# A change to a kernel

A Trainium2 kernel in raw Bass. Each change is traced through the code before it is run; then its result is given, and at the end why.

## The inputs

From the reference program:

~~~python
kernel_name = 'mk_seq_preln_d1_jaxref_r8_7d34bc'
_drawn_inputs = setup_inputs
def setup_inputs(seed: int=0):
    np.random.seed(seed)
    _w = jnp.asarray
    def _L0_attn_setup():
        import jax, jax.numpy as jnp
        import numpy as np
        key = jax.random.key(seed)
        k1, k2, k3 = jax.random.split(key, 3)
        N, S, D = (8, 256, 128)
        x = jax.random.normal(k1, (N, S, D), dtype=jnp.float32)
        std = np.sqrt(2.0 / D).astype(np.float32)
        w_lhs = jax.random.normal(k2, (1, 1, D), dtype=jnp.float32) * std
        w_rhs = jax.random.normal(k3, (1, 1, D), dtype=jnp.float32) * std
        return {'x': x, 'w_lhs': w_lhs, 'w_rhs': w_rhs}
    _L0_attn_in = _L0_attn_setup()
    def _L0_ffn_setup():
        import math
        import jax, jax.numpy as jnp
        import numpy as np
        TOP_K = 2
        _GELU_C = math.sqrt(2.0 / math.pi)
        def gelu_new(x):
            return 0.5 * x * (1.0 + jnp.tanh(_GELU_C * (x + 0.044715 * x * x * x)))
        key = jax.random.key(seed)
        ks = jax.random.split(key, 6)
        B, T, C, E, H = (2, 256, 128, 8, 512)
        s_in = 1.0 / math.sqrt(C)
        s_hid = 1.0 / math.sqrt(H)
        return {'x': jax.random.normal(ks[0], (B, T, C), dtype=jnp.float32), 'router_w': jax.random.normal(ks[1], (E, C), dtype=jnp.float32) * s_in, 'w_fc': jax.random.normal(ks[2], (E, C, H), dtype=jnp.float32) * s_in, 'b_fc': jax.random.normal(ks[3], (E, H), dtype=jnp.float32) * 0.02, 'w_proj': jax.random.normal(ks[4], (E, H, C), dtype=jnp.float32) * s_hid, 'b_proj': jax.random.normal(ks[5], (E, C), dtype=jnp.float32) * 0.02}
    _L0_ffn_in = _L0_ffn_setup()
    _d = {'L0_attn_x': _L0_attn_in['x'], 'L0_attn_w_lhs': _L0_attn_in['w_lhs'], 'L0_attn_w_rhs': _L0_attn_in['w_rhs'], 'L0_ffn_router_w': _L0_ffn_in['router_w'], 'L0_ffn_w_fc': _L0_ffn_in['w_fc'], 'L0_ffn_b_fc': _L0_ffn_in['b_fc'], 'L0_ffn_w_proj': _L0_ffn_in['w_proj'], 'L0_ffn_b_proj': _L0_ffn_in['b_proj']}
    _x0 = _d['L0_attn_x']
    _d['L0_attn_x'] = jax.random.normal(jax.random.fold_in(jax.random.key(seed), 1), (4, 1024, 128), dtype=_x0.dtype)
    del _x0
    return _d
def setup_inputs(seed=0):
    import zlib
    import numpy as np
    out = dict(_drawn_inputs(seed))
    spreads = {}
    factors = {'L0_ffn_b_fc': 6.116, 'L0_ffn_b_proj': 4.093}
    for name, (base, spread) in spreads.items():
        noise = np.random.default_rng([zlib.crc32(name.encode()), seed]).standard_normal(out[name].shape)
        drawn = base * np.exp(spread * noise) if base else spread * noise
        out[name] = jnp.asarray(drawn.astype(out[name].dtype))
    for name, factor in factors.items():
        out[name] = (out[name] * factor).astype(out[name].dtype)
    return out
~~~

## The kernel

This version passes the check below. Parts that the changes do not touch are left out, as marked.

~~~python
import math
from contextlib import ExitStack
import concourse.bass as bass
from concourse import mybir
P = 128
F32 = mybir.dt.float32
F32R = mybir.dt.float32r
F16 = mybir.dt.float16
U32 = mybir.dt.uint32
I32 = mybir.dt.int32
ALU = mybir.AluOpType
ACT = mybir.ActivationFunctionType
AX_X = mybir.AxisListType.X
RMAX = bass.bass_isa.ReduceOp.max
EPS = 1e-5
TOP = 2.0 ** 14
def preln_attention_moe(nc, x, w_lhs, w_rhs, router_wT, w_fc, b_fc, w_proj, b_proj, out):
    NT = x.shape[1]
    D = x.shape[2]
    E = router_wT.shape[1]
    HID = w_fc.shape[2]
    HC = HID // P
    B = 4
    BT = NT // B
    S = BT * P
    N = NT * P
    K = 2
    ROW = D + 2
    H = 2
    W = H * P
    NB = 8
    NTILES = -(-((K * N + E * (W - 1)) // W) // NB) * NB
    assert (K * 2 * S - E * (W - 1)) // W >= NB and (K * 3 * S - E * (W - 1)) // W >= 2 * NB
    GROUPS = [slice(0, NB), slice(NB, 2 * NB), slice(2 * NB, NTILES)]
    NH = 4
    NR = 2 * NB
    slots = nc.dram_tensor("slots", [E * N, ROW], F32, kind="Internal").ap()
    SPARE = K * N + E * W
    results = nc.dram_tensor("results", [SPARE + NTILES * W, D], F32, kind="Internal").ap()
    assert D == P and NT % (B * 8) == 0 and E == 8
    with ExitStack() as ctx:
        def sb(name, shape, dt):
            return ctx.enter_context(nc.sbuf_tensor(name, shape, dt))
        def sem(name):
            return ctx.enter_context(nc.semaphore(name))
        TU = BT // 2
        UNITS = 2 * B
        HALF = TU * P
        AUG = D + 1 + E
        RING = 12
        assert HALF == 512 and TU == 4
        res = sb("res", [P, NT, D], F32)
        h_all = sb("h_all", [P, 2 * BT * AUG], F32)
# ... lines 54 to 121 left out
        before = sb("before", [P, P], F16)
# ... lines 123 to 127 left out
        tiles_i = sb("tiles_i", [P, E], I32)
        tiles = sb("tiles", [P, E], F32)
        ends = [sb(f"ends{i}", [P, E], F32) for i in range(4)]
        last_row = sb("last_row", [P, E], F32)
# ... lines 132 to 160 left out
        bank = [ctx.enter_context(nc.psum_tensor(f"bank{i}", [P, 512], F32)) for i in range(2)]
        sc_ps = ctx.enter_context(nc.psum_tensor("sc_ps", [P, 4, 512], F32))
        av_ps = ctx.enter_context(nc.psum_tensor("av_ps", [P, 2, 512], F32))
        att = av_ps[:, :, :].rearrange("p a (t c) -> p (a t) c", t=2)
        def rank_at(b):
            return bank[1][:, 0:(BT + 1) * E] if b + 1 < B else av_ps[:, 1, 256:256 + (BT + 1) * E]
        x0_in = sem("x0_in")
        x_in = [sem(f"x_in{i}") for i in range(B)]
# ... lines 169 to 183 left out
        h_turned = sem("h_turned")
        hThi_made = sem("hThi_made")
# ... lines 186 to 189 left out
        rwhi_made = sem("rwhi_made")
        rwlo_made = sem("rwlo_made")
        hrw_made = sem("hrw_made")
        hrw_kept = sem("hrw_kept")
        xlogits_made = sem("xlogits_made")
        scored = sem("scored")
# ... lines 196 to 201 left out
        rows_spread = sem("rows_spread")
        again_shifted = sem("again_shifted")
        shifted = sem("shifted")
        exp_made = sem("exp_made")
        av_done = sem("av_done")
        inv_made = sem("inv_made")
# ... lines 208 to 218 left out
        h2lo_made = sem("h2lo_made")
        route_chain = sem("route_chain")
        gap_made = sem("gap_made")
        gate_exp = sem("gate_exp")
        taken_made = sem("taken_made")
        ranked = sem("ranked")
        ranks_made = sem("ranks_made")
        ranks_kept = sem("ranks_kept")
        slots_made = sem("slots_made")
        meta_made = sem("meta_made")
        peak_made = sem("peak_made")
        peaks_made = sem("peaks_made")
        scales_made = sem("scales_made")
        dve_chain = sem("dve_chain")
        waited_apart = sem("waited_apart")
        w_scaled = sem("w_scaled")
        w_split = sem("w_split")
        empty_made = sem("empty_made")
        emptied = sem("emptied")
        dispatched = [sem(f"dispatched{a}") for a in range(2)]
        table_made = sem("table_made")
        xs_in = [sem(f"xs_in{a}") for a in range(NB)]
        xT_made = sem("xT_made")
        first_turned = sem("first_turned")
        stepped = sem("stepped")
        gelu_done = sem("gelu_done")
        biased_made = sem("biased_made")
        gated_made = sem("gated_made")
        row_made = sem("row_made")
        returned = [sem(f"returned{a}") for a in range(NR)]
        results_in = [sem(f"results_in{b}") for b in range(B)]
        summed = sem("summed")
        added = sem("added")
        stored = sem("stored")
        block = ctx.enter_context(nc.Block())
        N_CONSTS = 22
        FIRST = [(r, c) for r in range(TU) for c in range(2)]
        SECOND = [(4, 0), (5, 0), (4, 1), (6, 0), (5, 1), (7, 0), (6, 1), (7, 1)]
        BLOCKS = FIRST + SECOND
        MAXES = len(FIRST) + len(SECOND)
        EXPS = 2 * BT
        def kept(r):
            return sc_ps[:, r % TU, :]
        def block_bank(n):
            r, c = BLOCKS[n]
            if n < len(FIRST):
                return kept(r) if c == 0 else bank[r % 2][:, :]
            return bank[(r + 1) % 2][:, :] if c == 0 else kept(r)
        def exp_source(n):
            if n < BT:
                return bank[(n // 2 + 1) % 2][:, :] if n % 2 else kept(n // 2)
            return kept(n - BT) if n < BT + TU else again[:, n - BT - TU, :]
        def exp_rows(n):
            if n < BT:
                return (n // 2, TU + n // 2)[n % 2]
            return (n - TU, n - BT - TU)[n >= BT + TU]
        SCORED_WITH = {9: 2, 11: 4, 13: 6}
        SCORED = [n for n in range(MAXES) if n not in SCORED_WITH]
        SHIFTS = BT + TU
        GROUP = 4
        def scored_at(b, n):
            return len(SCORED) * b + SCORED.index(n) + 1
        def shifted_at(b, n):
            return SHIFTS * b + n + 1
        def attended_at(m):
            return m // GROUP + 1
        def maxed_at(b, n):
            return MAXES * b + n + 1
        def exp_at(b, n):
            return EXPS * b + n + 1
        def token_tile(u, t):
            return u * TU + t
        PIECES = BT
        def piece(i):
            return raw_fc[:, i * HID:(i + 1) * HID], wfc_hi[:, i, :], wfc_lo[:, i, :]
        def over(ap, n):
            return ap.unsqueeze(1).to_broadcast([P, n, E])
        def per(ap, n):
            return ap.unsqueeze(2).to_broadcast([P, n, E])
        def make_table(eng, link, settle, group, parts=(0, 1)):
            of = GROUPS[group]
            last_group = group + 1 == len(GROUPS)
            n = of.stop - of.start
            k_, e_, row, last = tile_id[:, of], of_expert[:, of], tile_row[:, of], tile_last[:, of]
            if 0 in parts:
                link(eng.tensor_tensor(count[:, :], next_slot[:, :], region[:, :], ALU.subtract))
                yield
                settle()
                link(eng.tensor_scalar(tiles[:, :], count[:, :], float(W - 1) if last_group else 0.0, None, ALU.add))
                yield
                settle()
                link(eng.tensor_copy(tiles_i[:, :], tiles[:, :]))
                yield
                settle()
                link(eng.tensor_scalar(tiles_i[:, :], tiles_i[:, :], W.bit_length() - 1, None, ALU.logical_shift_right))
                yield
                settle()
                link(eng.tensor_copy(tiles[:, :], tiles_i[:, :]))
                yield
                settle()
                if group == 0:
                    link(eng.tensor_copy(ends[0][:, :], tiles[:, :]))
                    yield
                    settle()
                else:
                    link(eng.tensor_tensor(ends[0][:, :], tiles[:, :], used[:, :], ALU.subtract))
                    yield
                    settle()
                link(eng.tensor_scalar(last_row[:, :], count[:, :], float(-W), 0.0, ALU.add, ALU.max))
                yield
                settle()
                for i in range(3):
                    w = 1 << i
                    eng.tensor_copy(ends[i + 1][:, 0:w], ends[i][:, 0:w])
                    link(eng.tensor_tensor(ends[i + 1][:, w:E], ends[i][:, w:E], ends[i][:, 0:E - w], ALU.add))
                    yield
                    settle()
                link(eng.tensor_tensor(first[:, :], ends[3][:, :], ends[0][:, :], ALU.subtract))
                yield
                settle()
            if 1 in parts:
                link(eng.tensor_tensor(past[:, of, :], per(k_, n), over(ends[3][:, :], n), ALU.is_ge))
                yield
                settle()
                if group == 0:
                    link(eng.tensor_scalar(offset[:, :], first[:, :], float(-W), None, ALU.mult))
                    yield
                    settle()
                else:
                    link(eng.tensor_tensor(offset[:, :], used[:, :], first[:, :], ALU.subtract))
                    yield
# ... lines 350 to 410 left out
                if not last_group:
# ... lines 412 to 417 left out
                    if group == 0:
                        link(eng.tensor_tensor(used[:, :], taken_now[:, :], offset[:, :], ALU.subtract))
                    else:
                        link(eng.tensor_tensor(taken_now[:, :], taken_now[:, :], offset[:, :], ALU.subtract))
                        yield
# ... lines 423 to 427 left out
        def wait_apart(eng, sem, value):
            eng.wait_ge(sem, value)
            eng.sem_inc(waited_apart, 1)
        def later(i, least=1):
            return not isinstance(i, int) or i >= least
        def run_tiles(eng, load_experts, step, lag, ahead, between):
            for group in range(2):
# ... lines 435 to 452 left out
        def run_each_tile(load_experts, step, lag, between):
            for k in range(NTILES):
                if k in (NB, 2 * NB):
                    between(k // NB)
                if k % NB == 0:
                    load_experts(k)
                step(k, k % NB)
            load_experts(NTILES)
            for k in range(NTILES, NTILES + lag):
                step(k, k % NB)
        DIGIT = E.bit_length() - 1
        def no_experts(first):
            pass
        def expert_loader(engine, of):
            def load_digits(turn):
                return engine.value_load(turn_experts[0:1, bass.ds(turn, 1)], min_val=0, max_val=E ** NB - 1)
            def load_experts(first):
                if isinstance(first, int) and first == NTILES:
                    of.update({-3: of[NB - 3], -2: of[NB - 2], -1: of[NB - 1]})
                    return
                turn = first // NB
                if isinstance(first, int) and first == 0:
                    digits = {0: load_digits(turn)}
                else:
                    digits = {-1: load_digits(turn - 1), 0: load_digits(turn)}
                for place in range(-3 if -1 in digits else 0, NB):
                    of[place] = (digits[place // NB] >> (DIGIT * (place % NB))) & (E - 1)
            return load_experts
        def up_ps(a, c):
            return sc_ps[:, 2 * (a % 2) + c // 2, (c % 2) * W:(c % 2 + 1) * W]
        def tile_there(k):
            return not isinstance(k, int) or 0 <= k < NTILES
        def up_at(k):
            return k + 1
        def turned_at(k):
            return k - 1 if not isinstance(k, int) else max(k - 1, 1)
        def down_at(k):
            return k + 4
        @block.sync
        def _(sp):
# ... lines 493 to 507 left out
            def more_dispatched(group):
                sp.wait_ge(dispatched[group - 1], 16 * K * 2 * BT)
                sp.wait_ge(table_made, group + 1)
            def load(k, a):
                start = sp.value_load(tile_start[0:1, bass.ds(k, 1)], min_val=0, max_val=E * N - W)
                if later(k, NB):
                    if isinstance(k, int) and k < NB + 3:
                        sp.wait_ge(stepped, turned_at(k - NB))
                    sp.wait_ge(row_made, k - NB + 2)
                sp.dma_start(xs[a], slots[bass.ds(start, W), :].rearrange("(p h) r -> p h r", h=H)).then_inc(xs_in[a], 16)
# ... lines 518 to 529 left out
        def _(pool):
# ... lines 531 to 589 left out
            def low_part(i):
                raw, hi, lo = piece(i)
                pool.wait_ge(w_scaled, i + 1)
                pool.tensor_tensor(lo, raw, hi, ALU.subtract).then_inc(w_split, 1)
            EMPTY_PIECES = -(-E * H * ROW // HID)
            def clear_empty():
                pool.wait_ge(w_split, EMPTY_PIECES)
                pool.memset(empty, 0.0).then_inc(empty_made, 1)
                pool.wait_ge(empty_made, 1)
                pool.iota(empty[:, :, :, D], pattern=[[W, E], [1, H]], base=K * N, channel_multiplier=H,
                          allow_small_or_imprecise_dtypes=True).then_inc(empty_made, 1)
            def store_empty(half):
                pool.wait_ge(empty_made, 2)
                first = slots.rearrange("(e n) r -> e n r", e=E)[:, 0:W, :].rearrange("e (p h) r -> p e (h r)", h=H)
                of = slice(half * E // 2, (half + 1) * E // 2)
                pool.dma_start(first[:, of, :], empty[:, of, :, :].rearrange("p e h r -> p e (h r)")).then_inc(emptied, 16)
            def dispatch(b, i):
                t, k = divmod(i, K)
                n = b * BT + t
                pool.wait_ge(h2lo_made, n + 1)
                pool.wait_ge(meta_made, b + 1)
                if n == 0:
                    pool.wait_ge(emptied, 32)
                pool.indirect_dma_start(out=slots[:, :], out_offset=bass.IndirectOffsetOnAxis(ap=slot[:, n, k:k + 1], axis=0),
                                        in_=stage[:, b % 2, t, k, :], in_offset=None).then_inc(dispatched[b % 2], 16)
            def gate_powers(b):
                pool.wait_ge(gap_made, b + 1)
                if b >= 1:
                    pool.wait_ge(slots_made, 4 * b)
                pool.tensor_tensor(gate2[:, :], euler[:, :], gap[:, :], ALU.pow).then_inc(gate_exp, 1)
            PACE_OWN = (11, 12, 13, 14, 15)
            PACE_MAX = (0, 2, 4)
            PACE_NEXT = (0, 1, 2, 3, 4, 5, 6, 7)
            SCATTERS = K * BT
            assert len(PACE_OWN) + len(PACE_MAX) + len(PACE_NEXT) == SCATTERS
            def dispatch_own(b, part):
                for i, n in enumerate(PACE_OWN):
                    if (i >= 2) != part:
                        continue
                    pool.wait_ge(exp_made, exp_at(b + 1, n))
                    dispatch(b, i)
            def dispatch_max(b):
                for i, n in enumerate(PACE_MAX):
                    pool.wait_ge(max_made, maxed_at(b + 2, n))
                    dispatch(b, len(PACE_OWN) + i)
            def dispatch_next(b, part):
                for i, n in enumerate(PACE_NEXT):
                    if i // 4 == part:
                        pool.wait_ge(exp_made, exp_at(b + 2, n))
                        dispatch(b, len(PACE_OWN) + len(PACE_MAX) + i)
            for u in range(4):
                scale(u)
            for b in range(B):
# ... lines 643 to 661 left out
                if b >= 1:
                    gate_powers(b - 1)
                if b >= 1 and b + 1 < B:
                    dispatch_own(b - 1, 0)
                if b == B - 1:
# ... lines 667 to 674 left out
                scale_ln2(2 * b)
                if b >= 1 and b + 1 < B:
                    dispatch_own(b - 1, 1)
            for i in range(2, 11):
# ... lines 679 to 685 left out
            LAST_SCATTERS = {3: range(0, 4), 4: range(4, 7), 5: range(7, 10), 6: range(10, 13), 7: range(13, SCATTERS)}
            def give_back(k, a):
                pool.wait_ge(row_made, k + 1)
                pool.wait_ge(gated_made, k + 1)
                for h in range(H):
                    pool.indirect_dma_start(out=results[:, :], out_offset=bass.IndirectOffsetOnAxis(ap=result_row[a][:, h:h + 1], axis=0),
                                            in_=gated[a][h], in_offset=None).then_inc(returned[a], 16)
            def step(k, a):
                for i in LAST_SCATTERS.get(k, ()):
                    dispatch(B - 1, i)
                if k >= 4:
                    if tile_there(k):
                        pool.wait_ge(stepped, up_at(k))
                    give_back(k - 4, (k - 4) % NR)
            run_each_tile(no_experts, step, 4, lambda group: None)
        @block.scalar
        def _(act):
            def normalise(u, t):
                act.wait_ge(shift_made, u + 1)
                b = u // 2
                if b >= 2:
                    act.wait_ge(av_done, attended_at(EXPS * (b - 1) - 1))
                act.activation(h_aug[:, b % 2, (u % 2) * TU + t, 0:D], res[:, token_tile(u, t), :], ACT.Identity,
                               bias=shift[:, u % 2, t:t + 1], scale=rstd[:, u % 2, t:t + 1]).then_inc(h_made, 1)
            def high_parts(u):
                act.wait_ge(h_turned, u + 1)
                b = u // 2
                cols = slice((u % 2) * HALF, (u % 2 + 1) * HALF)
                src = bank[u % 2 if u < 2 else 0][:, :]
                act.activation(hT_hi[:, b % 2, cols], src, ACT.Copy).then_inc(hThi_made, 1)
                act.activation(q_hi[:, b % 2, cols], src, ACT.Copy, scale=w_d[:, 2:3]).then_inc(qhi_made, 1)
            def keep_rows(u):
                act.wait_ge(neg_turned, u + 1)
                act.activation(neg_rows[:, :], bank[0][:, :], ACT.Copy).then_inc(rows_made, 1)
            def keep_again(b, r):
                act.wait_ge(max_made, maxed_at(b, 2 * r + 1))
                act.activation(again[:, r, :], block_bank(2 * r + 1), ACT.Copy).then_inc(again_kept, 1)
            def exponent(b, n):
                m = EXPS * b + n
                if n < SHIFTS:
                    act.wait_ge(shifted, shifted_at(b, n))
                else:
                    act.wait_ge(again_shifted, TU * b + n - SHIFTS + 1)
                if m >= RING:
                    act.wait_ge(av_done, attended_at(m - RING))
                act.activation(probT[:, m % RING, :], exp_source(n), ACT.Exp).then_inc(exp_made, 1)
            def make_h2(u, t):
                act.wait_ge(ln2_shift, u + 1)
# ... lines 734 to 745 left out
            def split_weights(i):
                raw, hi, lo = piece(i)
                if i == 0:
                    act.wait_ge(scales_made, 1)
                act.activation(hi, raw, ACT.Copy, scale=scale_up[:, 0:1])
                act.activation(raw, raw, ACT.Copy, scale=scale_up[:, 0:1]).then_inc(w_scaled, 1)
# ... lines 752 to 759 left out
            for b in range(B):
# ... lines 761 to 775 left out
                for n in range(BT):
                    exponent(b, n)
                    if n == 0 and b >= 1:
                        make_h2(2 * b - 2, 3)
                    if n in (1, 2, 3, 4) and b + 1 < B:
                        u, t = divmod(2 * (n - 1), TU)
                        normalise(2 * b + 2 + u, t)
                        normalise(2 * b + 2 + u, t + 1)
                    if n in (3, 5) and b == 1:
                        split_weights((n + 3) // 2)
                    if n in (3, 4, 5) and b == 2:
                        split_weights(2 + n)
                    if n >= BT - 2 and b >= 1:
                        for t in (0, 1) if n == BT - 2 else (2, 3):
                            make_h2(2 * b - 1, t)
                keep_rows(2 * b + 1)
                for n in range(BT, EXPS):
                    if n == BT + 2 and b + 1 < B:
                        high_parts(2 * b + 2)
                    if n == BT + 5 and b + 1 < B:
                        high_parts(2 * b + 3)
                    exponent(b, n)
# ... lines 798 to 801 left out
            def copy_xT(k, a):
                if isinstance(k, int) and k < 2:
                    act.wait_ge(first_turned, k + 1)
                else:
                    act.wait_ge(stepped, turned_at(k))
                act.activation(xT[:, a % NH, :], bank[a % 2][:, :].bitcast(F16)[:, 0:2 * W], ACT.Copy).then_inc(xT_made, 1)
            def gelu(k, a):
                e = expert[a]
                act.wait_ge(stepped, up_at(k))
                if later(k, NH):
                    act.wait_ge(stepped, down_at(k - NH))
                for c in range(HC):
                    ins = act.activation(hid[:, a % NH, c, :], up_ps(a, c), ACT.Gelu_apprx_tanh,
                                         bias=bfc[:, e, c:c + 1], scale=scale_down[:, 0:1])
                ins.then_inc(gelu_done, 1)
            def step(k, a):
                if tile_there(k + 2):
                    copy_xT(k + 2, (a + 2) % NB)
                if tile_there(k):
                    gelu(k, a)
                if isinstance(k, int) and k < 2:
                    for t in (0, 1) if k == 0 else (2, 3):
                        make_h2(2 * B - 1, t)
            act.activation(gelu_ready[:, :], scale_down[:, 0:1], ACT.Gelu_apprx_tanh)
            act.wait_ge(table_made, 1)
            copy_xT(0, 0)
            copy_xT(1, 1)
            run_tiles(act, expert_loader(act, expert), step, 0, 1, lambda group: act.wait_ge(table_made, group + 1))
        @block.tensor
        def _(pe):
            pe.wait_ge(consts, N_CONSTS)
            def turn_h(u):
                b = u // 2
                o = bank[u % 2 if u < 2 else 0]
                for t in range(TU):
                    pe.wait_ge(h_made, token_tile(u, t) + 1)
                    mm = pe.transpose(o[:, t * P:(t + 1) * P], h_aug[:, b % 2, (u % 2) * TU + t, 0:D], ident[:, :])
                mm.then_inc(h_turned, 1)
            def parts_made(u):
                pe.wait_ge(hThi_made, u + 1)
                pe.wait_ge(qhi_made, u + 1)
                pe.wait_ge(hTlo_made, u + 1)
                pe.wait_ge(qlo_made, u + 1)
            def score(b, n):
                r, c = BLOCKS[n]
                rows = slice(r * P, (r + 1) * P)
                cols = slice(c * HALF, (c + 1) * HALF)
                a = b % 2
                o = block_bank(n)
                pe.matmul(o, q_hi[:, a, rows], hT_hi[:, a, cols], start=True, stop=False, skip_group_check=True)
                pe.matmul(o, q_hi[:, a, rows], hT_lo[:, a, cols], start=False, stop=False, skip_group_check=True)
                mm = pe.matmul(o, q_lo[:, a, rows], hT_hi[:, a, cols], start=False, stop=True, skip_group_check=True)
                if n in SCORED:
                    mm.then_inc(scored, 1)
            def turn_negs(u):
                pe.wait_ge(negs_made, u + 1)
                for t in range(TU):
                    mm = pe.transpose(bank[0][:, t * P:(t + 1) * P], neg_cols[:, t, :], ident[:, :])
                mm.then_inc(neg_turned, 1)
            def shift_scores(n):
                pe.matmul(exp_source(n), ones_r[:, :], neg_rows[:, :], start=False, stop=True, skip_group_check=True).then_inc(shifted, 1)
            def spread_rows():
                pe.matmul(bank[1][:, :], ones_r[:, :], neg_rows[:, :], start=True, stop=True, skip_group_check=True).then_inc(rows_spread, 1)
            def attend(b, n):
                m = EXPS * b + n
                pe.wait_ge(exp_made, m + 1)
                for t in range(TU):
                    mm = pe.matmul(att[:, t, 0:AUG], probT[:, m % RING, t * P:(t + 1) * P], h_aug[:, b % 2, exp_rows(n), :],
                                   start=(n % BT == 0 and t % 2 == 0), stop=(n % BT == BT - 1), skip_group_check=True)
                if m % GROUP == GROUP - 1:
                    mm.then_inc(av_done, 1)
            def route(b):
                pe.wait_ge(rwlo_made, 1)
                for t in range(BT):
                    rows = slice(t * P, (t + 1) * P)
                    o = bank[0][:, 2 * t * E:2 * (t + 1) * E]
                    pe.matmul(o, hT_hi[:, b % 2, rows], rw_parts[:, :], start=True, stop=False, skip_group_check=True)
                    mm = pe.matmul(o[:, 0:E], hT_lo[:, b % 2, rows], rw_hi, start=False, stop=True, skip_group_check=True)
                mm.then_inc(hrw_made, 1)
            def rank_batch(b):
                rank_ps = rank_at(b)
                pe.wait_ge(taken_made, b + 1)
                pe.matmul(rank_ps[:, :], before[:, :], taken[:, :, :].rearrange("p t e -> p (t e)"), start=True, stop=False,
                          skip_group_check=True)
                for t in range(BT):
                    later_tiles = rank_ps[:, (t + 1) * E:(BT + 1) * E].rearrange("p (t e) -> p t e", e=E)
                    mm = pe.matmul(later_tiles, ones16[:, :], taken[:, t:t + 1, :].to_broadcast([P, BT - t, E]), start=False,
                                   stop=(t == BT - 1), skip_group_check=True)
                mm.then_inc(ranked, 1)
            turn_h(0)
            turn_h(1)
            for b in range(B):
                if b == 0:
                    parts_made(0)
                else:
                    pe.wait_ge(exp_made, exp_at(b - 1, 8))
                score(b, 0)
                if b == 0:
                    parts_made(1)
                else:
                    attend(b - 1, 12)
                    parts_made(2 * b + 1)
                    route(b)
                    attend(b - 1, 13)
                    pe.wait_ge(hrw_kept, b + 1)
                score(b, 1)
                if b >= 1:
                    pe.wait_ge(exp_made, exp_at(b - 1, 9))
                score(b, 2)
                if b >= 1:
                    pe.wait_ge(again_shifted, TU * b)
                score(b, 3)
                if b >= 1:
                    pe.wait_ge(exp_made, exp_at(b - 1, 10))
                score(b, 4)
                if b >= 1:
                    attend(b - 1, 14)
                pe.wait_ge(again_kept, TU * b + 1)
                score(b, 5)
                if b >= 1:
                    pe.wait_ge(exp_made, exp_at(b - 1, 11))
                score(b, 6)
                pe.wait_ge(again_kept, TU * b + 2)
                score(b, 7)
                pe.wait_ge(again_kept, TU * b + 3)
                if b == 0:
                    route(0)
                    pe.wait_ge(hrw_kept, 1)
                else:
                    attend(b - 1, 15)
                turn_negs(2 * b)
                pe.wait_ge(again_kept, TU * b + 4)
                score(b, 8)
                pe.wait_ge(rows_made, 2 * b + 1)
                shift_scores(0)
                pe.wait_ge(max_made, maxed_at(b, 8))
                shift_scores(1)
                score(b, 9)
                shift_scores(2)
                pe.wait_ge(exp_made, exp_at(b, 0))
                score(b, 10)
                if b >= 1:
                    pe.wait_ge(res_made, 2 * b)
                    pe.wait_ge(lgpart_made, 2 * b)
                attend(b, 0)
                pe.wait_ge(max_made, maxed_at(b, 9))
                shift_scores(3)
                attend(b, 1)
                pe.wait_ge(exp_made, exp_at(b, 1))
                score(b, 11)
                shift_scores(4)
                pe.wait_ge(exp_made, exp_at(b, 2))
                score(b, 12)
                attend(b, 2)
                pe.wait_ge(max_made, maxed_at(b, 11))
                shift_scores(5)
                attend(b, 3)
                pe.wait_ge(exp_made, exp_at(b, 3))
                score(b, 13)
                shift_scores(6)
                pe.wait_ge(exp_made, exp_at(b, 4))
                score(b, 14)
                attend(b, 4)
                pe.wait_ge(max_made, maxed_at(b, 13))
                shift_scores(7)
                pe.wait_ge(exp_made, exp_at(b, 6))
                score(b, 15)
                pe.wait_ge(exp_made, exp_at(b, 5))
                if b >= 1:
                    rank_batch(b - 1)
                attend(b, 5)
                attend(b, 6)
                pe.wait_ge(exp_made, exp_at(b, 7))
                turn_negs(2 * b + 1)
                attend(b, 7)
                pe.wait_ge(rows_made, 2 * b + 2)
                shift_scores(8)
# ... lines 979 to 987 left out
                pe.wait_ge(lgpart_made, 2 * b + 1)
                attend(b, 8)
                attend(b, 9)
                attend(b, 10)
                if b + 1 < B:
                    parts_made(2 * b + 2)
                    turn_h(2 * b + 3)
                attend(b, 11)
            for n in range(12, EXPS):
                attend(B - 1, n)
            expert = {}
            def turn_slots(k, a):
                pe.wait_ge(xs_in[a], 16 * (k // NB + 1))
                if later(k, 2):
                    pe.wait_ge(xT_made, k - 1)
                o = bank[a % 2][:, :].bitcast(F16)
                for part in range(2):
                    for h in range(H):
                        x = xs[a][:, h, :].bitcast(F16)[:, part * D:(part + 1) * D]
                        mm = pe.transpose(o[:, part * W + h * P:part * W + (h + 1) * P], x, ident16[:, :])
                if isinstance(k, int) and k < 2:
                    mm.then_inc(first_turned, 1)
            def up(k, a):
                e = expert[a]
                pe.wait_ge(xT_made, k + 1)
                if later(k, 2):
                    pe.wait_ge(gelu_done, k - 1)
                for c in range(HC):
                    o = up_ps(a, c)
                    w = slice(c * P, (c + 1) * P)
                    pe.matmul(o, wfc_hi[:, e, w], xT[:, a % NH, 0:W], start=True, stop=False, skip_group_check=True)
                    pe.matmul(o, wfc_hi[:, e, w], xT[:, a % NH, W:2 * W], start=False, stop=False, skip_group_check=True)
                    mm = pe.matmul(o, wfc_lo[:, e, w], xT[:, a % NH, 0:W], start=False, stop=True, skip_group_check=True)
                mm.then_inc(stepped, 1)
            def down(k, a, of, last):
                e = of
                pe.wait_ge(gelu_done, k + 1)
                if isinstance(k, int) and k == 1:
                    pe.wait_ge(ranks_kept, B)
                if later(k, 2):
                    pe.wait_ge(biased_made, k - 1)
                for h in range(H):
                    s = slice(h * P, (h + 1) * P)
                    o = av_ps[:, a % 2, h * D:(h + 1) * D]
                    for c in range(HC):
                        mm = pe.matmul(o, hid[:, a % NH, c, s], wpr[:, e, c, :], start=(c == 0 and h == 0), stop=(c == HC - 1), skip_group_check=True)
                if last:
                    mm.then_inc(stepped, 1)
            def step(k, a):
                if tile_there(k + 2):
                    turn_slots(k + 2, (a + 2) % NB)
                if tile_there(k):
                    up(k, a)
                if isinstance(k, int) and k == 2:
                    rank_batch(B - 1)
                if later(k, 2):
                    down(k - 2, (a - 2) % NB, expert[a - 2], not tile_there(k + 1))
            pe.wait_ge(w_split, PIECES)
            pe.wait_ge(wpr_in, 16)
            pe.wait_ge(table_made, 1)
            turn_slots(0, 0)
            turn_slots(1, 1)
            run_tiles(pe, expert_loader(pe, expert), step, 2, 1, lambda group: pe.wait_ge(table_made, group + 1))
        @block.vector
        def _(dve):
            def take_stats(u):
                if u < 2:
                    dve.wait_ge((x0_in, x_in[0])[u], 16)
                else:
                    dve.wait_ge(x_in[u // 2], 16)
                for t in range(TU):
                    ins = dve.bn_stats(stats[:, u % 2, t, :], res[:, token_tile(u, t), :])
                ins.then_inc(stats_made, 1)
                dve.wait_ge(stats_made, u + 1)
                if u >= 2:
                    dve.wait_ge(mean_turned, u - 1)
                for t in range(TU):
                    ins = dve.bn_aggr(moments[:, u % 2, t, :], stats[:, u % 2, t, :])
                ins.then_inc(moments_made, 1)
                dve.wait_ge(moments_made, u + 1)
                if u >= 4:
                    dve.wait_ge(rstd_made, u - 3)
                dve.tensor_scalar(var_eps[:, u % 4, :], moments[:, u % 2, :, 1], EPS, None, ALU.add).then_inc(var_made, 1)
            def take_spread(u):
                dve.wait_ge(var_made, u + 1)
                dve.wait_ge(rstd_made, u + 1)
                at = slice((u % 2) * TU, (u % 2 + 1) * TU)
                dve.tensor_tensor(spread[:, (u // 2) % 2, at], var_eps[:, u % 4, :], rstd[:, u % 2, :], ALU.mult).then_inc(spread_made, 1)
            def low_parts(u):
                dve.wait_ge(hThi_made, u + 1)
                dve.wait_ge(qhi_made, u + 1)
                b = u // 2
                cols = slice((u % 2) * HALF, (u % 2 + 1) * HALF)
                src = bank[u % 2 if u < 2 else 0][:, :]
                dve.tensor_tensor(hT_lo[:, b % 2, cols], src, hT_hi[:, b % 2, cols].bitcast(F32), ALU.subtract).then_inc(hTlo_made, 1)
                dve.scalar_tensor_tensor(out=q_lo[:, b % 2, cols], in0=src, scalar=w_d[:, 2:3], in1=q_hi[:, b % 2, cols].bitcast(F32),
                                         op0=ALU.mult, op1=ALU.subtract).then_inc(qlo_made, 1)
            def keep_hrw(b):
                dve.wait_ge(hrw_made, b + 1)
                o = bank[0][:, 0:2 * BT * E].rearrange("p (t j e) -> p t e j", j=2, e=E)
                dve.tensor_reduce(h_aug[:, b % 2, :, D + 1:AUG], o, AX_X, ALU.add).then_inc(hrw_kept, 1)
                dve.wait_ge(hrw_kept, b + 1)
                dve.wait_ge(spread_made, 2 * b + 2)
                if b >= 2:
                    dve.wait_ge(lg_made, 2 * b - 2)
                dve.tensor_tensor(x_logits[:, b % 2, :, :], h_aug[:, b % 2, :, D + 1:AUG], bc(spread[:, b % 2, :], BT), ALU.mult).then_inc(xlogits_made, 1)
            chain = [0]
            def link(ins):
                chain[0] += 1
                ins.then_inc(dve_chain, 1)
                dve.wait_ge(dve_chain, chain[0])
            def find_peaks(i):
                if i == 0:
                    dve.wait_ge(wfc_in, 16)
                dve.tensor_reduce(piece_peak[:, i:i + 1], piece(i)[0], AX_X, ALU.max,
                                  apply_absolute_value=True).then_inc(piece_peaks, 1)
            def join_peaks():
                dve.wait_ge(piece_peaks, PIECES)
                dve.tensor_reduce(peak[:, :], piece_peak[:, :], AX_X, ALU.max).then_inc(peak_made, 1)
            def find_scales():
                dve.wait_ge(peaks_made, 1)
                link(dve.tensor_scalar(peaks[:, :], peaks[:, :], 2.0 ** -90, 2.0 ** 100, ALU.max, ALU.min))
                link(dve.tensor_scalar(pow2[:, :].bitcast(U32), peaks[:, :].bitcast(U32), 0x7F800000, None, ALU.bitwise_and))
                link(dve.reciprocal(scale_up[:, :], pow2[:, :]))
                link(dve.tensor_scalar(scale_up[:, :], scale_up[:, :], TOP, None, ALU.mult))
                dve.sem_inc(scales_made, 1)
                link(dve.tensor_scalar(scale_down[:, :], pow2[:, :], 1.0 / TOP, None, ALU.mult))
            def row_max(b, n):
                r, c = BLOCKS[n]
                if n in SCORED_WITH:
                    dve.wait_ge(shifted, shifted_at(b, SCORED_WITH[n]))
                else:
                    dve.wait_ge(scored, scored_at(b, n))
                dve.tensor_reduce(neg_piece[:, r // TU, r % TU, c:c + 1], block_bank(n), AX_X, ALU.max, negate=True).then_inc(max_made, 1)
            def shift_again(b, r):
                dve.wait_ge(rows_spread, b + 1)
                dve.wait_ge(again_kept, TU * b + r + 1)
                dve.tensor_tensor(again[:, r, :], again[:, r, :], bank[1][:, :], ALU.add).then_inc(again_shifted, 1)
            def join_max(u):
                b, half = divmod(u, 2)
                dve.wait_ge(max_made, maxed_at(b, (7, 15)[half]))
                dve.tensor_reduce(neg_max[:, half, :], neg_piece[:, half, :, :], AX_X, ALU.min).then_inc(neg_chain, 1)
                dve.wait_ge(neg_chain, 2 * u + 1)
                if u >= 1:
                    dve.wait_ge(neg_turned, u)
                dve.tensor_copy(neg_cols[:, :, 0].bitcast(F32R), neg_max[:, half, :]).then_inc(neg_chain, 1)
                dve.wait_ge(neg_chain, 2 * u + 2)
                dve.tensor_tensor(neg_cols[:, :, 1], neg_max[:, half, :], neg_cols[:, :, 0], ALU.subtract).then_inc(negs_made, 1)
            def bc(ap, n=BT):
                return ap.unsqueeze(2).to_broadcast([P, n, E])
            def add_attention(u):
                b, half = divmod(u, 2)
                dve.wait_ge(av_done, attended_at(EXPS * b + (7, 15)[half]))
                dve.reciprocal(inv_sum[:, half, :], att[:, :, D]).then_inc(inv_made, 1)
                dve.wait_ge(inv_made, u + 1)
                for t in range(TU):
                    n = token_tile(u, t)
                    ins = dve.scalar_tensor_tensor(out=res[:, n, :], in0=att[:, t, 0:D], scalar=inv_sum[:, half, t:t + 1],
                                                   in1=res[:, n, :], op0=ALU.mult, op1=ALU.add)
                ins.then_inc(res_made, 1)
                dve.tensor_tensor(lg_part[:, :, :], att[:, :, D + 1:AUG], bc(inv_sum[:, half, :], TU), ALU.mult).then_inc(lgpart_made, 1)
            def add_logits(u):
                b, half = divmod(u, 2)
                dve.wait_ge(lgpart_made, u + 1)
                dve.wait_ge(xlogits_made, b + 1)
                at = slice(half * TU, (half + 1) * TU)
                dve.tensor_tensor(lg[:, at, :], lg_part[:, :, :], x_logits[:, b % 2, at, :], ALU.add).then_inc(lg_made, 1)
            def take_stats2(u):
                dve.wait_ge(res_made, u + 1)
                for t in range(TU):
                    ins = dve.bn_stats(stats2[:, u % 2, t, :], res[:, token_tile(u, t), :])
                ins.then_inc(ln2_stats, 1)
            def take_moments2(u):
                dve.wait_ge(ln2_stats, u + 1)
                if u >= 2:
                    dve.wait_ge(ln2_mean, u - 1)
                for t in range(TU):
                    ins = dve.bn_aggr(moments2[:, u % 2, t, :], stats2[:, u % 2, t, :])
                ins.then_inc(ln2_moments, 1)
                dve.wait_ge(ln2_moments, u + 1)
                if u >= 2:
                    dve.wait_ge(ln2_rstd, u - 1)
                dve.tensor_scalar(var2[:, u % 2, :], moments2[:, u % 2, :, 1], EPS, None, ALU.add).then_inc(ln2_var, 1)
            def split_h2(u, t):
                n = token_tile(u, t)
                b = u // 2
                dve.wait_ge(h2_made, n + 1)
                dve.wait_ge(h2hi_made, n + 1)
                part = stage[:, b % 2, (u % 2) * TU + t, :, :].bitcast(F16)
                dve.tensor_tensor(part[:, :, D:2 * D], h2[:, t, :].unsqueeze(1).to_broadcast([P, K, D]), part[:, :, 0:D], ALU.subtract).then_inc(h2lo_made, 1)
            done = [0]
            def route_link(ins):
                done[0] += 1
                ins.then_inc(route_chain, 1)
            def route_settle():
                dve.wait_ge(route_chain, done[0])
            def note(ins):
                chain[0] += 1
                ins.then_inc(dve_chain, 1)
            def settle():
                dve.wait_ge(dve_chain, chain[0])
# ... lines 1189 to 1217 left out
            def find_gap(b):
                route_link(dve.tensor_tensor(first_id[:, :], best[:, :, 1], best[:, :, 0], ALU.subtract))
                route_settle()
                dve.wait_ge(ln2_rstd, 2 * b + 2)
                if b >= 1:
                    dve.wait_ge(gate_exp, b)
                dve.tensor_tensor(gap[:, :], first_id[:, :], rstd2[:, b % 2, :], ALU.mult).then_inc(gap_made, 1)
            def keep_ranks(b):
                rank_ps = rank_at(b)
                dve.wait_ge(ranked, b + 1)
                dve.tensor_tensor(rank[:, :, :], rank_ps[:, 0:BT * E].rearrange("p (t e) -> p t e", e=E),
                                  next_slot[:, :].unsqueeze(1).to_broadcast([P, BT, E]), ALU.add).then_inc(ranks_made, 1)
                dve.wait_ge(ranks_made, b + 1)
                dve.tensor_tensor(next_slot[:, :], next_slot[:, :], rank_ps[:, BT * E:(BT + 1) * E], ALU.add).then_inc(ranks_kept, 1)
# ... lines 1232 to 1257 left out
            dve.wait_ge(rwhi_made, 1)
            dve.tensor_tensor(rw_lo, rwT[:, :], rw_hi.bitcast(F32), ALU.subtract).then_inc(rwlo_made, 1)
            dve.wait_ge(consts, N_CONSTS)
            take_spread(0)
# ... lines 1262 to 1264 left out
            for b in range(B):
                for n in range(8):
                    row_max(b, n)
                    if b >= 1 and n == 0:
                        add_logits(2 * b - 2)
                        take_stats2(2 * b - 2)
                    if b >= 1 and n == 1:
                        take_moments2(2 * b - 2)
                    if b >= 1 and n >= 6:
                        split_h2(2 * b - 2, n - 6)
                if b == 0:
# ... lines 1276 to 1284 left out
                if b >= 1:
# ... lines 1286 to 1288 left out
                    next(choose)
                else:
                    find_peaks(0)
                row_max(b, 10)
                if b >= 1:
                    take_stats2(2 * b - 1)
                else:
                    find_peaks(1)
                    find_peaks(2)
                row_max(b, 11)
                if b >= 1:
                    take_moments2(2 * b - 1)
                    next(choose)
                    next(choose)
                else:
                    find_peaks(3)
                row_max(b, 12)
                if b >= 1:
                    for _ in range(4):
                        next(choose)
                else:
                    find_peaks(4)
                    find_peaks(5)
                row_max(b, 13)
                if b >= 1:
                    for _ in choose:
                        pass
                    if b == B - 1:
                        for _ in range(4):
                            next(first_table)
                else:
                    find_peaks(6)
                row_max(b, 14)
# ... lines 1322 to 1381 left out
            def keep_rows(k, a):
                dve.wait_ge(xs_in[a], 16 * (k // NB + 1))
                if k >= NB:
                    dve.wait_ge(gated_made, k - NB + 1)
                if k >= NR:
                    dve.wait_ge(returned[k % NR], 16 * H * (k // NR))
                dve.tensor_copy(row_gate[:, a, :], xs[a][:, :, D + 1])
                dve.tensor_tensor(result_row[k % NR][:, :], xs[a][:, :, D], spare_row[:, k, :], ALU.max).then_inc(row_made, 1)
            def add_bias(k, a, of):
                e = of
                dve.wait_ge(stepped, down_at(k))
                o = av_ps[:, a % 2, 0:H * D].rearrange("p (h d) -> p h d", h=H)
                y = biased[:, a % NH, :, :]
                dve.tensor_tensor(y, o, bpr[:, bass.ds(e, 1), :].to_broadcast([P, H, D]), ALU.add).then_inc(biased_made, 1)
            def gate(k, a):
                dve.wait_ge(biased_made, k + 1)
                if k >= NR:
                    dve.wait_ge(returned[k % NR], 16 * H * (k // NR))
                for h in range(H):
                    ins = dve.tensor_scalar(gated[k % NR][h], biased[:, a % NH, h, :], row_gate[:, a, h:h + 1], None, ALU.mult)
                ins.then_inc(gated_made, 1)
# ... lines 1403 to 1431 left out
_INS = ['L0_attn_x', 'L0_attn_w_lhs', 'L0_attn_w_rhs', 'L0_ffn_router_w', 'L0_ffn_w_fc', 'L0_ffn_b_fc',
        'L0_ffn_w_proj', 'L0_ffn_b_proj']
def kernel(**inputs):
# ... lines 1435 to 1453 left out
    for name, a in laid.items():
        a = _np.ascontiguousarray(a)
        arrays[f"in_{name}_dram"] = a
        args.append(nc.dram_tensor(f"in_{name}_dram", a.shape, _mybir.dt.from_np(a.dtype), kind="ExternalInput").ap())
    out = nc.dram_tensor("out_0_dram", laid["x"].shape, _mybir.dt.float32, kind="ExternalOutput").ap()
    preln_attention_moe(nc, *args, out)
    r = _run(nc, [arrays], core_ids=[0])
    got = r.results[0]["out_0_dram"]
    return _np.ascontiguousarray(got.transpose(1, 0, 2)).reshape(n_b, n_s, d)
~~~

## The check

Each version is built for the chip and then run in the instruction-level simulator with its race detector on. The run must end, and the outputs must be finite and agree with the reference within bounds. A version can fail by a data race, a semaphore race, a deadlock, NaN or inf, wrong values, a read of memory that it has not written, or a refusal by the build. The simulator fills memory that was never written with NaN and refuses most reads of bytes that still belong to an earlier tile.

## Change 1, to the kernel above

~~~diff
--- before.py
+++ after.py
@@ -862,22 +862,25 @@
                 pe.matmul(exp_source(n), ones_r[:, :], neg_rows[:, :], start=False, stop=True, skip_group_check=True).then_inc(shifted, 1)
             def spread_rows():
                 pe.matmul(bank[1][:, :], ones_r[:, :], neg_rows[:, :], start=True, stop=True, skip_group_check=True).then_inc(rows_spread, 1)
-            def attend(b, n):
+            def attend(b, n, parts=range(TU)):
                 m = EXPS * b + n
-                pe.wait_ge(exp_made, m + 1)
-                for t in range(TU):
+                if 0 in parts:
+                    pe.wait_ge(exp_made, m + 1)
+                for t in parts:
                     mm = pe.matmul(att[:, t, 0:AUG], probT[:, m % RING, t * P:(t + 1) * P], h_aug[:, b % 2, exp_rows(n), :],
                                    start=(n % BT == 0 and t % 2 == 0), stop=(n % BT == BT - 1), skip_group_check=True)
-                if m % GROUP == GROUP - 1:
+                if m % GROUP == GROUP - 1 and TU - 1 in parts:
                     mm.then_inc(av_done, 1)
-            def route(b):
-                pe.wait_ge(rwlo_made, 1)
-                for t in range(BT):
+            def route(b, tiles=range(BT)):
+                if 0 in tiles:
+                    pe.wait_ge(rwlo_made, 1)
+                for t in tiles:
                     rows = slice(t * P, (t + 1) * P)
                     o = bank[0][:, 2 * t * E:2 * (t + 1) * E]
                     pe.matmul(o, hT_hi[:, b % 2, rows], rw_parts[:, :], start=True, stop=False, skip_group_check=True)
                     mm = pe.matmul(o[:, 0:E], hT_lo[:, b % 2, rows], rw_hi, start=False, stop=True, skip_group_check=True)
-                mm.then_inc(hrw_made, 1)
+                if BT - 1 in tiles:
+                    mm.then_inc(hrw_made, 1)
             def rank_batch(b):
                 rank_ps = rank_at(b)
                 pe.wait_ge(taken_made, b + 1)
@@ -899,10 +902,14 @@
                 if b == 0:
                     parts_made(1)
                 else:
-                    attend(b - 1, 12)
+                    for t in range(TU):
+                        attend(b - 1, 12, (t,))
+                        route(b, (t,))
                     parts_made(2 * b + 1)
-                    route(b)
-                    attend(b - 1, 13)
+                    for t in range(TU):
+                        attend(b - 1, 13, (t,))
+                        if t < 2:
+                            route(b, (TU + 2 * t, TU + 2 * t + 1))
                     pe.wait_ge(hrw_kept, b + 1)
                 score(b, 1)
                 if b >= 1:
~~~

### Trace

1. Hunks in order.
   - `attend` gains `parts`. The `exp_made` wait moves under `0 in parts`, and the `av_done` increment under `TU - 1 in parts`. It reads `probT` and `h_aug`, and writes `av_ps` (two banks).
   - `route` gains `tiles`. The `rwlo_made` wait moves under `0 in tiles`, and the `hrw_made` increment under `BT - 1 in tiles`. It reads `hT_hi`, `hT_lo`, `rw_parts` and `rw_hi`, and writes `bank[0]` columns 0 to 127.
   - The b >= 1 call site alternates quarters of `attend(b - 1, 12)` with `route` tiles 0 to 3, then calls `parts_made(2 * b + 1)`. After that it alternates quarters of `attend(b - 1, 13)` with tiles 4,5 and 6,7.

2. Constants: BT is 8, since x is (4, 1024, 128), NT is 32 and B is 4. TU is 4, UNITS is 8, EXPS is 16, GROUP is 4 and E is 8. The printed assertion HALF == 512 agrees.

3. Does splitting `attend` lose a wait or an increment? For b = 1, n = 12, m = 12. Part (0,) waits `exp_made >= 13`, and parts 1 to 3 follow on the same in-order queue. The increment needs m % 4 == 3, but 12 and 13 give 0 and 1, so neither version increments. For the last trip, b = 3, the call has m = 44 and 45, again residues 0 and 1. The default calls contain both 0 and 3. Counts are unchanged.

4. Does splitting `route` lose anything? Tiles (0,) wait on `rwlo_made`. Tile 7 appears only in (6, 7), at t = 1, which gives one `hrw_made` per batch. `route(0)` uses the full range. Counts are unchanged.

5. Do accumulation groups disturb each other when interleaved? `attend` writes `av_ps` and `route` writes `bank[0]`, which are separate 2 KiB banks. For n = 12 and 13, `start` is false because n % 8 is 4 and 5. Within `route` a `start=True` on tile t clears the bits of `bank[0]`, but tile t-1 is already complete and gets no further matmul, so its data stays. This closes.

6. Do tiles 0 to 3 have their inputs before `parts_made(2 * b + 1)`? Rows 0 to 511 are the columns of unit 2b, whose `hT_hi` and `hT_lo` come from `high_parts(2b)` and `low_parts(2b)`. The preceding iteration ran `parts_made(2 * b + 2)` with its own b, which is unit 2b here. The input reads are ordered.

7. Who else uses `bank[0]` when tiles 0 to 3 now write it? The end of the preceding iteration has `turn_h(2 * b + 3)`, unit 2b+1 in the current b. For u >= 2, `o = bank[u % 2 if u < 2 else 0]` is `bank[0]`, and four transposes fill all 512 columns. The readers are ACT, in `high_parts(u)`, which does `src = bank[...0]` twice (into `hT_hi` and `q_hi`), and DVE, in `low_parts(u)`, which reads the same `src` twice. Completion of all four reads is signalled by `hThi_made`, `qhi_made`, `hTlo_made` and `qlo_made`, and PE waits for all four only in `parts_made`. Before the change, `route(b)` stood after `parts_made(2 * b + 1)`. Now the first four tiles stand before it.

8. Could another wait order those reads before tile 0's write? Take b = 1, unit 3. The PE waits passed after `turn_h(3)` are: `attend(0, 11)` on `exp_made >= 12`, `exp_at(0, 8)`, `attend(0, 12)` on `exp_made >= 13`, and `route(1, (0,))` on `rwlo_made >= 1`, which `route(0)` had already passed. The ACT queue in batch 0 runs `for n in range(BT, EXPS)`. At n = 12 it issues `exponent(0, 12)`. At n = BT + 5 = 13 it issues `high_parts(2 * b + 3)`, which is unit 3, and only then `exponent(0, 13)`. So the 13th `exp_made` is posted by an instruction that precedes `high_parts(3)` on ACT. It says nothing about either read of `bank[0]`. The DVE reads come later still, since `low_parts(3)` waits `hThi_made >= 4` and `qhi_made >= 4`.

9. Trip by hand, b = 1. `exp_made` reaches 13. PE runs `att` part 0 and then `route(1, (0,))`, which writes `bank[0]` columns 0 to 15. Meanwhile ACT, its `h_turned >= 4` wait met by `turn_h(3)`, reads columns 0 to 511 of that bank twice. Then `route` writes 16:32, 32:48 and 48:64 after short `attend` quarters. Nothing makes PE wait for ACT or DVE, so the write and the reads of the same bytes are unordered. The same holds for b = 2 (unit 5, `exp_made >= 29`) and b = 3 (unit 7, `exp_made >= 45`).

10. What does the clash mean? The Trainium skill's PSUM page states that a TensorE write and a ScalarE or VectorE read of the same bank and quadrant at once is a collision, and its rule is to semaphore-guard PSUM by bank and quadrant. Where PE arrives first, columns 0 to 63 of the turned h of unit 2b+1 become router sums, so `hT_hi`, `q_hi` and their low parts would also be wrong. That value fault follows from the same unordered pair.

11. Remaining places. Tiles 4 to 7 read columns 512 to 1023 and write `bank[0]` after `parts_made(2 * b + 1)`, so both are ordered. `hrw_made` now follows the wait for `exp_made` of exponent 13, which needs `again_shifted` from DVE. Whether DVE calls `keep_hrw` before that shift is in lines left out, so a cycle there can be neither shown nor excluded. The shapes and operand kinds of the matmuls are unchanged, so no new build rule applies.

12. Weighing: the count and accumulation checks close. The `bank[0]` write by tiles 0 to 3 against the ACT and DVE reads of unit 2b+1 is unordered on every schedule from b = 1 on. A race report is forecast ahead of any comparison of values; a cycle over `keep_hrw` stays only a possibility.

Verdict before the run: it fails with a data race (chance of passing: 3 in 100).

### Result

The version failed with a data race.

~~~text
PsumBankConflict: PSUM bank conflict (core 0): Activation READ(bank0) and the earlier PE WRITE(bank0) both use PSUM bank 0, partitions 0-31, and nothing orders them: the earlier instruction is PE instruction #158 and engine Activation is only synchronized with PE instructions through #145.
Prior Instruction I-3412 :  PE Matmult out=[dt.float32@bank0_set+16:[[512, 128], [1, 8]]] in=[dt.float32r@rw_parts_set:[[16, 128], [1, 8]], dt.float32r@hT_lo_set+1152:[[2048, 128], [1, 128]]] start_tensor_calc=False stop_tensor_calc=True tile_size=(128, 128) tile_position=(0, 0) 
Current Instruction I-1532 : ACT Activation wait:S[h_turned]>=4 out=[dt.float32r@hT_hi_set+1536:[[2048, 128], [1, 512]]] in=[dt.float32@bank0_set:[[512, 128], [1, 512]], 0, 1, 0] func=ActivationFunctionType.Copy  update:S[hThi_made]++1
~~~

## Trying a fix

Step 9 found this fault. I-3412 writes tile 1 at bank0 column 16 from hT_lo+1152; I-1532 is unit 3's first high_parts read, into hT_hi+1536. All route tiles must follow parts_made(2 * b + 1), with hrw_made still before attend 13, given step 11's possible cycle.

~~~diff
--- before.py
+++ after.py
@@ -903,12 +903,9 @@
                     parts_made(1)
                 else:
+                    parts_made(2 * b + 1)
                     for t in range(TU):
                         attend(b - 1, 12, (t,))
-                        route(b, (t,))
-                    parts_made(2 * b + 1)
-                    for t in range(TU):
-                        attend(b - 1, 13, (t,))
-                        if t < 2:
-                            route(b, (TU + 2 * t, TU + 2 * t + 1))
+                        route(b, (2 * t, 2 * t + 1))
+                    attend(b - 1, 13)
                     pe.wait_ge(hrw_kept, b + 1)
                 score(b, 1)
~~~

The four waits of parts_made now precede every route write, and route stays interleaved with attend. Attend 12 posts no semaphore, so moving those waits ahead of it withholds nothing from ACT or DVE. Tile 7 still posts one hrw_made per batch, before attend 13 waits, as in the passing kernel; this removes the possible keep_hrw cycle. The banks and accumulation groups stay separate. The remaining risk is a left-out dependency, which appears small. Chance of passing: 95 in 100.

The patched version passed the check.

The run confirms that the reported pair is now ordered; the patched version was not run on a chip. The patch cures the fault, at a price: `attend(b - 1, 12)` now also waits for four parts that it does not read, and `attend(b - 1, 13)` is no longer interleaved. In the cause, "must" is too strong for "`hrw_made` still before attend 13": that is a precaution over left-out lines, and no run tested it alone.

## Why change 1 failed

Waits placed ahead of a PSUM write have to cover the bank's readers. Before the change, `parts_made(2 * b + 1)` stood before the whole of `route(b)` and covered both the input parts and the reads of `bank[0]`.

That a TensorE write meeting a ScalarE or VectorE read in one bank and quadrant raises an error and corrupts data comes from the Trainium skill's PSUM page, so a chip is harmed when they overlap (not run).

The trace in hindsight. The forecast was right. Steps 7 to 9 decided it: the bank's readers, the PE wait covering them, and `exp_made` preceding `high_parts(3)` on Activation. The failing run confirms the Activation side; the DVE reads in `low_parts`, and b = 2 and 3, were not reported and follow from the same code only. Step 11's possible cycle through `keep_hrw` rests on left-out lines. The runs do not settle it: the first stopped at the conflict, and the patched version posts `hrw_made` before `attend(b - 1, 13)`.

To carry over. When matmuls are moved ahead of a wait to interleave them, list every earlier ScalarE or VectorE access to the PSUM bank they write. Check that the waits still standing before them cover those accesses, directly or through another wait, and not just the writes of their inputs.
